# A change to a kernel

A Trainium2 kernel in raw Bass. Each change is traced through the code before it is run; then its result is given, and at the end why.

## The inputs

From the reference program:

~~~python
kernel_name = 'mk_gnn_preln_d1_gnn_r64_26ff06'
~~~

The reference program's inputs, by name, type and shape:

~~~text
x: float32 [100000, 64]
src: int32 [25000]
dst: int32 [25000]
edge_attr_4: float32 [25000, 4]
L0_gnn_deg_hist: float32 [11]
L0_gnn_weight: float32 [1, 64, 64]
L0_gnn_W_e: float32 [3, 64]
L0_gnn_b_e: float32 [64]
L0_gnn_W_pre: float32 [192, 64]
L0_gnn_b_pre: float32 [64]
L0_gnn_W_post: float32 [832, 64]
L0_gnn_b_post: float32 [64]
L0_gnn_W_ih: float32 [192, 64]
L0_gnn_W_hh: float32 [192, 64]
L0_gnn_b_ih: float32 [192]
L0_gnn_b_hh: float32 [192]
~~~

## The kernel

This version passes the check below. Parts that the changes do not touch are left out, as marked.

~~~python
import concourse.bass as bass
from concourse import mybir
from contextlib import ExitStack
NODES, C, EDGES = 100000, 64, 25000
P = 128
BLOCKS = 25
GROUPS = 32
ROWS = P * GROUPS
STRIDE = (NODES - ROWS) // (BLOCKS - 1)
CHUNKS = 4
GC = GROUPS // CHUNKS
TILES = 8
EB = P * TILES
HALF = EB // 2
LAST_TILES = -(-(EDGES - (BLOCKS - 1) * EB) // P)
TH = TILES // 2
ALL_TILES = BLOCKS * TILES
EDGES_PADDED = BLOCKS * EB
RC = EDGES_PADDED // P
OUT_OF_RANGE = 1 << 20
BIG = 1.5e38
EPS = 1e-5
PARTS = 3
AR = 5
KEEP_ROW = PARTS * PARTS * AR
PER_STEP = 29
# ... lines 27 to 37 left out
class At:
    def __init__(self, j, off):
        self.j, self.off = j, off
    def times(self, per, plus=0):
        c = per * self.off + plus
        return c if self.j is None else self.j * (2 * per) + c
    def pair(self, per):
        c = per * (self.off // 2 + 1)
        return c if self.j is None else self.j * per + c
    def next(self, n=1):
        return At(self.j, self.off + n)
    @property
    def par(self):
        return self.off % 2
# ... lines 52 to 55 left out
def gnn_kernel(nc, x, gidx, keys, key_b, attr_r, by_row, by_channel, biases, b_pre, deg_hist, ident, out):
    f32, bf16, i32 = mybir.dt.float32, mybir.dt.bfloat16, mybir.dt.int32
    ALU, ACT, AX = mybir.AluOpType, mybir.ActivationFunctionType, mybir.AxisListType.X
    ctx = ExitStack()
    with ctx:
# ... lines 61 to 66 left out
        cnt_rows = nc.dram_tensor("cnt_rows", (P, RC), f32, kind="Internal").ap()
# ... lines 68 to 74 left out
        SIDX = sb("SIDX", [P, ALL_TILES], i32)
        COEFS = sb("COEFS", [P, ALL_TILES, 4])
        ID = sb("ID", [P, P])
# ... lines 78 to 91 left out
        X = [sb(f"X{i}", [P, GROUPS, C]) for i in range(2)]
        XN = [sb(f"XN{i}", [P, GROUPS, C]) for i in range(2)]
        OUT = sb("OUT", [P, GROUPS, C])
# ... lines 95 to 105 left out
        SSQ = sb("SSQ", [P, GROUPS + 2 * TILES])
        VAR = sb("VAR", [P, GROUPS + 2 * TILES])
        RSTD = sb("RSTD", [P, GROUPS + 2 * TILES])
        IX = [sb(f"IX{i}", [P, 2 * TILES], i32) for i in range(2)]
# ... lines 110 to 117 left out
        VTS = sb("VTS", [P, EB])
        H = sb("H", [P, HALF])
        CAP = sb("CAP", [P, HALF])
        S = sb("S", [P, EB])
        MX = [sb(f"MX{i}", [P, EB]) for i in range(2)]
        MS = sb("MS", [P, TILES, 2 * C])
        M2 = sb("M2", [P, TILES, C])
        MST = sb("MST", [P, EB])
        T1 = sb("T1", [P, TH, 2 * C])
        OS = sb("OS", [P, TH, C])
        HOT = sb("HOT", [P, EB])
        RZ = sb("RZ", [P, TILES, 2 * C])
# ... lines 130 to 134 left out
        SIX = [sb(f"SIX{i}", [P, TILES], i32) for i in range(2)]
        TIN = pb("TIN", [P, 512])
        TOUT = pb("TOUT", [P, 512])
        GATE = pb("GATE", [P, 4, 512])
        EP = pb("EP", [P, EB])
        EPT = EP[:, :].rearrange("p (t c) -> p t c", c=2 * C)
        EPW = EP[:, :].rearrange("p (t c) -> p t c", c=4 * C)
        KEYS = sb("KEYS", [P, 4, RC], i32)
        KL, NL, KR, PR = (KEYS[:, k, :] for k in range(4))
        spare = XN[1][:, :, :].rearrange("p g c -> p (g c)")
        AR_IN = spare[:, 0:4 * RC].rearrange("p (k c) -> p k c", k=4)
        W0 = sb("W0", [P, ALL_TILES])
        W1 = sb("W1", [P, ALL_TILES])
        W2 = sb("W2", [P, ALL_TILES])
# ... lines 149 to 156 stand in the diff
        CARRY = sb("CARRY", [1, P + 1])
        LAST = sb("LAST", [P, 1])
        CNT_R = sb("CNT_R", [P, RC])
        CNT_T = sb("CNT_T", [RC // 2, 2, P])
        AE = spare[:, 4 * RC:(4 + AR) * RC].rearrange("p (k c) -> p k c", k=AR)
        APART = X[1][:, :, :].rearrange("p g c -> p (g c)").bitcast(bf16)[:, 0:PARTS * AR * RC]\
            .rearrange("p (i k c) -> p i k c", i=PARTS, k=AR)
        ONE = sb("ONE", [P, 1])
# ... lines 165 to 173 left out
        WAUP = sb("WAUP", [AR, PARTS, C], bf16)
# ... lines 175 to 179 left out
        BPART = sb("BPART", [1, PARTS, 4 * C], bf16)
# ... lines 181 to 184 left out
        LG = sb("LG", [P, ALL_TILES])
        ILG = sb("ILG", [P, ALL_TILES])
        NOEDGE = sb("NOEDGE", [P, 8])
        M1D = sb("M1D", [C, 2, C])
        names = """index_loaded setup_loaded ident_loaded zeroed flags_made iota_made logs_ready split_saved split_loaded
            prep prep_ready cnt_saved cnt_loaded weights_ready chain chain_act tables_ready
            x_loaded0 x_loaded1 stored0 stored1 blocks_final att_loaded0 att_loaded1
            td_done td_copied gates_done sig_r sig_z t_u tanh_d y_ready to_done out_done
# ... lines 193 to 201 stand in the diff
        def rows(t, start):
            return t[bass.ds(start, ROWS), :].rearrange("(p g) c -> p g c", p=P)
        loads = [
            (CHP[:, :], by_channel), (ROWP[:, :], by_row), (DH[:, :], deg_hist.partition_broadcast(P)),
            (BIHH[:, :], biases), (WAU[AR - 1:AR, :], b_pre), (KEYS[:, :, :], keys), (AR_IN[:, :, :], attr_r), (KB, key_b),
        ]
        SETUP_LOADS = 16 * len(loads)
# ... lines 209 to 215 left out
        def _(sp):
            sp.dma_start(GIDX[:, :], gidx).then_inc(q["index_loaded"], 16)
            sp.dma_start(X[0][:, :, :], rows(x, 0)).then_inc(x_loaded[0], 16)
            sp.dma_start(ID[:, :], ident).then_inc(q["ident_loaded"], 16)
            for to, of in loads:
                sp.dma_start(to, of).then_inc(q["setup_loaded"], 16)
            sp.wait_ge(q["flags_made"], 1)
            sp.dma_start(wau_rows, WAUP[:, :, :]).then_inc(q["split_saved"], 16)
            sp.wait_ge(q["flags_made"], 2)
            sp.dma_start(bias_rows, BPART[:, :, :]).then_inc(q["split_saved"], 16)
# ... lines 226 to 231 stand in the diff
            sp.wait_ge(q["zeroed"], 1)
            n = 0
            for j in range(PARTS):
                for i in range(PARTS):
                    at = (j * PARTS + i) * AR
                    sp.dma_start(WAUG[at:at + AR, 0:C], wau_rows[:, j, :]).then_inc(q["split_loaded"], 16)
                    n += 1
            for a in range(2):
                sp.dma_start(SBIAS[0:PARTS, a, :], bias_rows[0, :, :]).then_inc(q["split_loaded"], 16)
# ... lines 241 to 244 left out
            def load_attributes(b):
                start = b.times(EB)
                start = start if isinstance(start, int) else sp.snap(start)
                wait(sp, q["qk_done"], b.next(-1).times(2))
                for j in range(PARTS):
                    sp.dma_start(ATT[b.par][j * PARTS * AR:(j + 1) * PARTS * AR, :], attr_flat[:, bass.ds(start, EB)])\
                        .then_inc(att_loaded[b.par], 16)
                sp.dma_start(ATT[b.par][KEEP_ROW:KEEP_ROW + 1, :], keep_flat[:, bass.ds(start, EB)])\
                    .then_inc(att_loaded[b.par], 16)
            def load_next(i):
                then = i.next().times(STRIDE)
                then = then if isinstance(then, int) else sp.snap(then)
                sp.dma_start(X[1 - i.par][:, :, :], rows(x, then)).then_inc(x_loaded[1 - i.par], 16)
                load_attributes(i.next())
            def step(i, more=True):
                here = i.times(STRIDE)
                here = here if isinstance(here, int) else sp.snap(here)
                if more:
                    load_next(i)
                if i.j is not None or i.off > 0:
                    sp.wait_ge(stored[1 - i.par], i.next(-1).pair(16))
                    sp.sem_inc(q["blocks_final"], 1)
                sp.wait_ge(q["out_done"], i.times(CHUNKS, CHUNKS))
# ... lines 268 to 283 stand in the diff
                step(At(j, 3))
            step(At(None, BLOCKS - 1), more=False)
            sp.wait_ge(stored[0], At(None, BLOCKS - 1).pair(16))
            sp.sem_inc(q["blocks_final"], 1)
        @block.gpsimd
        def _(pool):
            pool.memset(ATT[0][:, :], 0.0)
# ... lines 291 to 297 left out
            pool.memset(CARRY[:, :], 0.0)
            pool.memset(ONE[:, :], 1.0).then_inc(q["zeroed"], 1)
            pool.wait_ge(q["zeroed"], 1)
            pool.affine_select(out=SELK[:, :], in_=SELK[:, :], compare_op=ALU.not_equal, fill=1.0, base=-KEEP_ROW,
                               pattern=[[0, P]], channel_multiplier=1)
            pool.iota(IDX[:, :], pattern=[[1, RC]], base=0, channel_multiplier=RC,
                      allow_small_or_imprecise_dtypes=True)
            pool.iota(LATEC[:, 1:2], pattern=[[1, 1]], base=2 * STRIDE, channel_multiplier=STRIDE,
# ... lines 306 to 308 left out
            def seen(sem, count):
                wait(pool, sem, count)
                pool.sem_inc(q["count_seen"], 1)
            FIRST = 5
            def gather(b, part):
                if part == 0:
                    at = b.times(2 * TILES)
                    at = at if isinstance(at, int) else pool.snap(at)
                    pool.tensor_copy(IX[b.par][:, :], GIDX[:, bass.ds(at, 2 * TILES)]).then_inc(q["gather_index"], 1)
                    if b.j is not None or b.off > 1:
                        keep_x(b.next(-2))
                        seen(q["xd_kept"], b.times(1, -1))
                    seen(q["gather_index"], b.times(1, 1))
                for t in range(TILES)[:FIRST] if part == 0 else range(TILES)[FIRST:]:
                    for w in range(2):
                        pool.indirect_dma_start(
                            XG[b.par][:, t, w, :], None, x,
                            bass.IndirectOffsetOnAxis(IX[b.par][:, 2 * t + w:2 * t + w + 1], 0),
                            bounds_check=bound, oob_is_err=False).then_inc(gathered[b.par], 16)
            def keep_x(b):
                pool.tensor_copy(XD[b.par][:, :, :], XG[b.par][:, :, 0, :]).then_inc(q["xd_kept"], 1)
            def centre_edges(b):
                seen(q["edge_means_ready"], b.times(1, 1))
                wait_h = b.times(1)
                if not (isinstance(wait_h, int) and wait_h <= 0):
                    seen(q["h_kept"], wait_h)
                pool.tensor_tensor(EC[:, :, :, :].rearrange("p t w c -> p (t w) c"),
                                   XG[b.par][:, :, :, :].rearrange("p t w c -> p (t w) c"),
                                   spread(MEAN[:, E0:E1], C), ALU.subtract).then_inc(q["ec_ready"], 1)
            def centre_rows(b):
                seen(q["row_means_ready"], b.times(1, 1))
                wait_td = b.next(-1).times(CHUNKS)
                if not (isinstance(wait_td, int) and wait_td <= 0):
                    seen(q["td_done"], wait_td)
                pool.tensor_tensor(XN[b.par][:, :, :], X[b.par][:, :, :], spread(MEAN[:, 0:E0], C), ALU.subtract)\
                    .then_inc(q["xc_ready"], 1)
            def finish(b, tiles=TILES):
# ... lines 346 to 349 left out
                pool.tensor_tensor(RES[b.par][:, 0:tiles, :], DG[:, 0:tiles, :], XD[b.par][:, 0:tiles, :], ALU.add)\
                    .then_inc(q["res_done"], 1)
                seen(q["res_done"], b.times(1, 1))
            def scatter(b, final=False, tiles=TILES):
                at = b.times(TILES)
                at = at if isinstance(at, int) else pool.snap(at)
                pool.tensor_copy(SIX[b.par][:, :], SIDX[:, bass.ds(at, TILES)]).then_inc(q["scatter_index"], 1)
                seen(q["scatter_index"], b.times(1, 1))
                seen(q["blocks_final"], BLOCKS if final else b.times(1, 2))
# ... lines 359 to 364 left out
            def send(b, tiles):
                number = b.times(1)
                number = number if isinstance(number, int) else pool.snap(number)
                with pool.If(any_late > 0):
# ... lines 369 to 373 left out
            def step(i, rows=True, more=True, ends=True):
                if ends:
                    finish(i.next(-2))
                if more:
                    gather(i.next(2), 0)
                else:
                    keep_x(i)
                if rows:
                    centre_edges(i.next())
                    centre_rows(i.next())
                if ends:
# ... lines 385 to 396 stand in the diff
            pool.wait_ge(q["any_late"], 1)
            any_late = pool.value_load(LATE[0:1, BLOCKS:BLOCKS + 1], min_val=0, max_val=1)
            with pool.Fori(0, (BLOCKS - 5) // 2) as j:
                step(At(j, 2))
                step(At(j, 3))
            step(At(None, BLOCKS - 3))
            step(At(None, BLOCKS - 2), more=False)
            before_last, last = At(None, BLOCKS - 2), At(None, BLOCKS - 1)
            finish(At(None, BLOCKS - 3))
            scatter(At(None, BLOCKS - 3))
# ... lines 407 to 411 left out
            with pool.If(any_late > 0):
                for par in range(2):
                    pool.wait_ge(scattered[par], 16 * TILES * ((BLOCKS + 1 - par) // 2))
                with pool.Fori(0, BLOCKS) as b:
                    at = pool.snap(b * TILES)
                    pool.tensor_copy(SIX[0][:, :], SIDX[:, bass.ds(at, TILES)]).then_inc(q["park_index"], 1)
                    pool.dma_start(RES[0][:, :, :].rearrange("p t c -> p (t c)"),
                                   parked[bass.ds(b, 1), :, :].rearrange("a p c -> p (a c)")).then_inc(q["park_loaded"], 16)
                    pool.wait_ge(q["park_index"], b + 1)
                    pool.sem_inc(q["count_seen"], 1)
                    pool.wait_ge(q["park_loaded"], b * 16 + 16)
                    pool.sem_inc(q["count_seen"], 1)
                    rows_to_out(SIX[0], RES[0], q["park_done"])
                    pool.wait_ge(q["park_done"], b * (16 * TILES) + 16 * TILES)
                    pool.sem_inc(q["count_seen"], 1)
            with pool.Else():
                pool.wait_ge(scattered[0], 16 * (TILES * ((BLOCKS + 1) // 2 - 1) + LAST_TILES))
                pool.wait_ge(scattered[1], 16 * TILES * (BLOCKS // 2))
        @block.vector
        def _(dve):
            done = [0]
            base = [At(None, 0), 0]
            def chained(ins):
                ins.then_inc(q["chain"], 1)
                done[0] += 1
            def settle():
                dve.wait_ge(q["chain"], base[0].times(PER_STEP, base[1] + done[0]))
            def link(ins):
                chained(ins)
                settle()
            made = {}
# ... lines 443 to 450 stand in the diff
                xg = XG[b.par][:, :, :, :].rearrange("p t w c -> p (t w) c")
                making("sum_e", dve.tensor_reduce(SUM[:, E0:E1], xg, AX, ALU.add))
            def edge_means(b):
                after("sum_e")
                ts(MEAN[:, E0:E1], SUM[:, E0:E1], 1.0 / C, None, ALU.mult).then_inc(q["edge_means_ready"], 1)
            def row_sums(b):
                dve.wait_ge(x_loaded[b.par], b.pair(16))
                making("sum", dve.tensor_reduce(SUM[:, 0:E0], X[b.par][:, :, :], AX, ALU.add))
            def row_means(b):
                after("sum")
                ts(MEAN[:, 0:E0], SUM[:, 0:E0], 1.0 / C, None, ALU.mult).then_inc(q["row_means_ready"], 1)
            def edge_squares(b):
                dve.wait_ge(q["edge_squares"], b.times(1, 1))
                making("ssq_e", dve.tensor_reduce(SSQ[:, E0:E1], ESQ[:, :, :], AX, ALU.add))
            def row_squares(b):
# ... lines 466 to 472 stand in the diff
                wait(dve, q["xn_scaled"], b.times(CHUNKS - SCALED // GC))
                making("rstd", dve.reciprocal(RSTD[:, :], VAR[:, :]))
            def normalise(b):
                after("rstd")
                xn = XN[b.par][:, 0:SCALED, :]
                tt(xn, xn, spread(RSTD[:, 0:SCALED], C), ALU.mult).then_inc(q["xn_done"], 1)
            def coefficients(b):
                at = b.times(TILES)
                at = at if isinstance(at, int) else dve.snap(at)
                making("coef", ts(COEF[b.par][:, :, :], COEFS[:, bass.ds(at, TILES), :], 1.0, None, ALU.mult))
            def weights(b):
                after("coef")
                rs = RSTD[:, E0:E1].rearrange("p (t w) -> p t w", w=2)
                making("rw", tt(RW[:, :, :], rs, spread(COEF[b.par][:, :, 3], 2), ALU.mult))
            def weighted(b):
                after("rw")
                wait(dve, q["vt_done"], b.times(2))
                stt(V[:, :, :].rearrange("p t (w c) -> p t w c", w=2), EC[:, :, :, :], 0.0, spread(RW[:, :, :], C),
                    ALU.max, ALU.mult).then_inc(q["norm_done"], 1)
            def keep_h(b):
                stt(HO[b.par][:, :, 0:C], EC[:, :, 0, :], 0.0,
                    spread(RSTD[:, E0:E1].rearrange("p (t w) -> p t w", w=2)[:, :, 0], C), ALU.max, ALU.mult)\
                    .then_inc(q["h_kept"], 1)
            def reset_n(i, c):
                dve.wait_ge(q["sig_r"], i.times(CHUNKS, c + 1))
                dve.wait_ge(q["gates_done"], i.times(4 * CHUNKS, 4 * c + 3))
                making("t", stt(T[:, :], GATE[:, 2, :], DB[:, 2:3], SR[c % 2][:, :], ALU.add, ALU.mult))
            def input_n(i, c):
                after("t")
                dve.wait_ge(q["gates_done"], i.times(4 * CHUNKS, 4 * c + 4))
                wait(dve, q["tanh_d"], i.times(CHUNKS, c - 1))
                tt(U[c % 2][:, :], T[:, :], GATE[:, 3, :], ALU.add).then_inc(q["t_u"], 1)
            def mix_less(i, c):
                dve.wait_ge(q["tanh_d"], i.times(CHUNKS, c + 1))
                making("d", tt(D[:, :], HT[c % 2][:, :], NN[c % 2][:, :], ALU.subtract))
            def mix_times(i, c):
                after("d")
                dve.wait_ge(q["sig_z"], i.times(CHUNKS, c + 1))
                making("d", tt(D[:, :], D[:, :], SZ[c % 2][:, :], ALU.mult))
            def mix_plus(i, c):
                after("d")
                wait(dve, q["to_done"], i.times(CHUNKS, c - 1))
                tt(Y[c % 2][:, :], D[:, :], NN[c % 2][:, :], ALU.add).then_inc(q["y_ready"], 1)
            def add_x(i, c):
                dve.wait_ge(q["to_done"], i.times(CHUNKS, c + 1))
                if c == 0 and (i.j is not None or i.off > 0):
                    dve.wait_ge(stored[1 - i.par], i.next(-1).pair(16))
# ... lines 520 to 530 stand in the diff
                m0 = -BIG if first else MX[i.par if h else 1 - i.par][:, before:before + 1]
                dve.tensor_tensor_scan(S[:, cols], EP[:, HALF:EB], H[:, :], s0, ALU.mult, ALU.add)
                dve.tensor_tensor_scan(MX[i.par][:, cols], CAP[:, :], EP[:, 0:HALF], m0, ALU.min, ALU.max)\
                    .then_inc(q["scan_done"], 1)
            def means(i):
                dve.wait_ge(q["st_done"], i.times(1, 1))
                wait(dve, q["t2_done"], i.times(2))
                tt(MS[:, :, :], EPT, spread(COEF[i.par][:, :, 0], P), ALU.mult).then_inc(q["ms_read"], 1)
            def means_squared(i):
                dve.wait_ge(q["ms_read"], i.times(1, 1))
                making("m2", tt(M2[:, :, :], MS[:, :, 0:C], MS[:, :, 0:C], ALU.mult))
            def variances(i):
                after("m2")
                making("v", tt(MS[:, :, C:P], MS[:, :, C:P], M2[:, :, :], ALU.subtract))
            def variances_up(i):
                after("v")
                ts(MS[:, :, C:P], MS[:, :, C:P], 0.0, EPS, ALU.max, ALU.add).then_inc(q["v_ready"], 1)
            def post_scaled(b, h):
                tiles = slice(TH * h, TH * h + TH)
                dve.wait_ge(q["o_done"], b.times(2, h + 1))
                t1 = T1[:, :, :].rearrange("p t (k c) -> p t k c", k=2)
                making("t1", tt(t1, EPW[:, :, C:3 * C].rearrange("p t (k c) -> p t k c", k=2),
                                spread(COEF[b.par][:, tiles, 1:3], C), ALU.mult))
            def post_sum(b, h):
                after("t1")
                making("os", tt(OS[:, :, :], T1[:, :, 0:C], T1[:, :, C:P], ALU.add))
            def post_id(b, h):
                tiles = slice(TH * h, TH * h + TH)
                after("os")
                tt(HO[b.par][:, tiles, C:P], OS[:, :, :], EPW[:, :, 0:C], ALU.add).then_inc(q["od_done"], 1)
            def edge_reset_n(b, h):
                tiles = slice(TH * h, TH * h + TH)
                dve.wait_ge(q["sig_g"], b.times(2, h + 1))
                making("tg", tt(TG[:, :, :], EPW[:, :, 2 * C:3 * C], RZ[:, tiles, 0:C], ALU.mult))
            def edge_input_n(b, h):
                tiles = slice(TH * h, TH * h + TH)
                after("tg")
                tt(UG[:, tiles, :], TG[:, :, :], EPW[:, :, 3 * C:4 * C], ALU.add).then_inc(q["gru_u"], 1)
            def edge_mix_less(b, tiles=TILES):
                dve.wait_ge(q["tanh_g"], b.times(2, 2 if tiles == TILES else 1))
                wait(dve, q["res_done"], b.times(1))
                t = slice(0, tiles)
                making("dg", tt(DG[:, t, :], HO[b.par][:, t, 0:C], NG[:, t, :], ALU.subtract))
            def edge_mix_times(b, tiles=TILES):
                t = slice(0, tiles)
                after("dg")
                making("dg", tt(DG[:, t, :], DG[:, t, :], RZ[:, t, C:P], ALU.mult))
            def edge_mix_plus(b, tiles=TILES):
                t = slice(0, tiles)
                after("dg")
                tt(DG[:, t, :], DG[:, t, :], NG[:, t, :], ALU.add).then_inc(q["mix_done"], 1)
            def step(i, new=True, old=True):
# ... lines 583 to 661 left out
            b0 = At(None, 0)
            row_sums(b0)
            row_means(b0)
            dve.wait_ge(q["setup_loaded"], SETUP_LOADS)
            dve.wait_ge(q["prep"], 1)
            copy(QW[0:C, 0:C], GATE[0:C, 1, 0:C])
            ts(QW[0:C, C:P], GATE[0:C, 1, 0:C], -1.0, None, ALU.mult)
            copy(QW[C:P, 0:C], GATE[C:P, 1, C:P])
            ts(QW[C:P, C:P], GATE[C:P, 1, C:P], -1.0, None, ALU.mult)
            copy(M1D[:, 0, :], GATE[0:C, 2, 0:C])
            copy(M1D[:, 1, :], GATE[0:C, 2, 0:C])
            copy(WAU[0:4, :], GATE[0:4, 3, 0:C])
            tt(BROW[:, 0:2 * C], BIR[:, 0:2 * C], BHR[:, 0:2 * C], ALU.add)
            copy(BROW[:, 2 * C:3 * C], BHR[:, 2 * C:3 * C])
            link(copy(BROW[:, 3 * C:4 * C], BIR[:, 2 * C:3 * C]))
            tt(BROW[:, 0:2 * C], BROW[:, 0:2 * C], EP[0:1, 0:2 * C], ALU.add)
            tt(BROW[:, 3 * C:4 * C], BROW[:, 3 * C:4 * C], EP[0:1, 2 * C:3 * C], ALU.add)
            dve.wait_ge(q["logs_ready"], 1)
            link(dve.tensor_reduce(AVG[:, :], LDH[:, :], AX, ALU.add))
            link(ts(AVG[:, :], AVG[:, :], 1.0 / 11, None, ALU.mult))
            dve.reciprocal(IAVG[:, :], AVG[:, :])
            link(dve.reciprocal(NOEDGE[:, 4:5], NOEDGE[:, 3:4]))
            tt(NOEDGE[:, 1:2], NOEDGE[:, 3:4], IAVG[:, :], ALU.mult)
            link(tt(NOEDGE[:, 2:3], NOEDGE[:, 4:5], AVG[:, :], ALU.mult))
            link(tt(NOEDGE[:, 2:3], NOEDGE[:, 2:3], NOEDGE[:, 1:2], ALU.mult))
            link(ts(NOEDGE[:, 1:3], NOEDGE[:, 1:3], EPS ** 0.5, None, ALU.mult))
            link(dve.memset(NOEDGE[:, 0:1], EPS ** 0.5))
            dve.sem_inc(q["prep_ready"], 1)
            for i in range(PARTS):
                link(copy(WAUP[:, i, :], WAU[:, :] if i == 0 else WAUR[:, :]))
                if i < PARTS - 1:
                    link(tt(WAUR[:, :], WAU[:, :] if i == 0 else WAUR[:, :], WAUP[:, i, :], ALU.subtract))
            dve.sem_inc(q["flags_made"], 1)
            for i in range(PARTS):
                link(copy(BPART[:, i, :], BROW[:, :] if i == 0 else BRES[:, :]))
                if i < PARTS - 1:
                    link(tt(BRES[:, :], BROW[:, :] if i == 0 else BRES[:, :], BPART[:, i, :], ALU.subtract))
            dve.sem_inc(q["flags_made"], 1)
            dve.wait_ge(q["iota_made"], 1)
            copy(W2[:, :], KR[:, :])
# ... lines 702 to 719 stand in the diff
                    r = slice(C * h, C * h + C)
                    tt(DW[r, g, r], TIN[r, C * g:C * g + C], WHH2[r, C * g:C * g + C], ALU.add)
                copy(SW[C:P, C * g:C * g + C], WIH2[C:P, C * g:C * g + C])
                tt(SW[0:C, C * g:C * g + C], TIN[0:C, C * g:C * g + C], WHH2[0:C, C * g:C * g + C], ALU.add)
            for h in range(2):
                r = slice(C * h, C * h + C)
                copy(DW[r, 2, r], WHH2[r, 2 * C:3 * C])
                copy(DW[r, 3, r], TIN[r, 2 * C:3 * C])
            copy(SW[0:C, 2 * C:3 * C], WHH2[0:C, 2 * C:3 * C])
            copy(SW[0:C, 3 * C:4 * C], TIN[0:C, 2 * C:3 * C])
# ... lines 730 to 765 stand in the diff
            dve.wait_ge(q["split_loaded"], 16 * 11)
            link(copy(WAUG[:, C:P], WAUG[:, 0:C]))
            link(ts(WAUG[:, C:P], WAUG[:, 0:C], -1.0, None, ALU.mult))
            dve.wait_ge(q["prep"], 6)
            copy(W0[:, 0:RC // 2], GATE[:, 0, 0:RC // 2])
            link(copy(W0[:, RC // 2:RC], GATE[:, 0, P:P + RC // 2]))
            dve.sem_inc(q["prep_ready"], 1)
            copy(COEFS[:, :, 3], EW[:, :])
            dve.reciprocal(COEFS[:, :, 0], W0[:, :])
            dve.wait_ge(q["logs_ready"], 2)
            dve.reciprocal(ILG[:, :], LG[:, :])
            link(ts(COEFS[:, :, 1], LG[:, :], IAVG[:, 0:1], None, ALU.mult))
            link(ts(ILG[:, :], ILG[:, :], AVG[:, 0:1], None, ALU.mult))
            link(tt(COEFS[:, :, 2], ILG[:, :], COEFS[:, :, 1], ALU.mult))
            dve.sem_inc(q["tables_ready"], 1)
# ... lines 781 to 794 stand in the diff
                    step(At(j, 2 + k))
            base[0] = At(None, BLOCKS - 1)
            step(At(None, BLOCKS - 1), new=False)
            last = At(None, BLOCKS - 1)
            add_x(last, 3)
            post_scaled(last, 0)
            post_sum(last, 0)
# ... lines 802 to 808 left out
        def _(act):
# ... lines 810 to 813 left out
            act_on(LDH[:, :], DH[:, :], ACT.Ln, bias=ONE[:, 0:1])
            act_on(NOEDGE[:, 3:4], ONE[:, :], ACT.Ln, bias=ONE[:, 0:1]).then_inc(q["logs_ready"], 1)
# ... lines 816 to 820 left out
            def row_squares(b):
                act.wait_ge(q["xc_ready"], b.times(1, 1))
                wait(act, q["var_ready"], b.times(1))
                act_on(SQ[:, :, :], XN[b.par][:, :, :], ACT.Square).then_inc(q["row_squares"], 1)
# ... lines 825 to 838 left out
            def take_h(i, c):
# ... lines 840 to 842 left out
                act_on(HT[c % 2][:, :], TIN[:, :], ACT.Relu).then_inc(q["td_copied"], 1)
            def gates_rz(i, c):
                act.wait_ge(q["gates_done"], i.times(4 * CHUNKS, 4 * c + 1))
                wait(act, q["t_u"], i.times(CHUNKS, c - 1))
                act_on(SR[c % 2][:, :], GATE[:, 0, :], ACT.Sigmoid, bias=DB[:, 0:1]).then_inc(q["sig_r"], 1)
                act.wait_ge(q["gates_done"], i.times(4 * CHUNKS, 4 * c + 2))
                wait(act, q["y_ready"], i.times(CHUNKS, c - 1))
                act_on(SZ[c % 2][:, :], GATE[:, 1, :], ACT.Sigmoid, bias=DB[:, 1:2]).then_inc(q["sig_z"], 1)
# ... lines 851 to 854 left out
            def messages(i, h):
# ... lines 856 to 859 left out
                act_on(CAP[:, :], EP[:, HALF:EB], ACT.Copy, scale=2 * BIG, bias=-BIG).then_inc(q["qk_evac"], 1)
            def edge_gates_rz(b, h):
# ... lines 862 to 864 left out
                act_on(RZ[:, tiles, :], EPW[:, :, 0:2 * C], ACT.Sigmoid).then_inc(q["sig_g"], 1)
            def edge_gate_n(b, h):
                tiles = slice(TH * h, TH * h + TH)
                act.wait_ge(q["gru_u"], b.times(2, h + 1))
                act_on(NG[:, tiles, :], UG[:, tiles, :], ACT.Tanh).then_inc(q["tanh_g"], 1)
            def halves_out(b, to, turned, read, copied, halves=2):
                for h in range(halves):
                    act.wait_ge(turned, b.times(2, h + 1))
                    wait(act, read, b.times(2))
                    cols = slice(HALF * h, HALF * h + HALF)
                    act_on(to[:, cols], EP[:, cols], ACT.Copy).then_inc(copied, 1)
# ... lines 876 to 879 left out
            def take_ho(b, halves=2):
                halves_out(b, HOT, q["t3_done"], q["g_done"], q["t3_copied"], halves)
            def step(i, new=True, old=True):
                p, n = i.next(-1), i.next()
                take_h(i, 1)
                messages(i, 0)
                gate_n(i, 0)
                gates_rz(i, 1)
                scale_rows(i, 2)
                take_h(i, 2)
                gate_n(i, 1)
                scale_rows(i, 3)
                messages(i, 1)
                gates_rz(i, 2)
                if new:
                    edge_squares(n)
                take_h(i, 3)
                if new:
                    row_squares(n)
                gate_n(i, 2)
                if old:
                    take_ho(p)
                    edge_gates_rz(p, 0)
                roots(i, new)
                gates_rz(i, 3)
                if old:
                    edge_gate_n(p, 0)
                    edge_gates_rz(p, 1)
                if new:
                    take_h(n, 0)
                gate_n(i, 3)
                if old:
                    edge_gate_n(p, 1)
                take_moments(i)
# ... lines 914 to 921 stand in the diff
            take_h(At(None, 0), 0)
            gates_rz(At(None, 0), 0)
            take_v(At(None, 0))
            step(At(None, 0), old=False)
            step(At(None, 1))
            with act.Fori(0, (BLOCKS - 3) // 2) as j:
                step(At(j, 2))
                step(At(j, 3))
            last = At(None, BLOCKS - 1)
            step(last, new=False)
# ... lines 932 to 935 left out
        def _(pe):
            mm, tr = pe.matmul, pe.transpose
# ... lines 938 to 940 left out
            mm(GATE[:, 1, 0:P], WT2[:, :, :].rearrange("k a c -> k (a c)"),
               WPRE[:, 0:2, :].rearrange("k a c -> k (a c)"), start=True, stop=True)
            mm(GATE[0:C, 2, 0:C], WP0[:, :], WT2[:, 0, :], start=True, stop=True)
            mm(GATE[0:4, 3, 0:C], WET[:, :], WPRE[:, 2, :], start=True, stop=True)
            mm(EP[0:1, 0:3 * C], BPC[:, :], WIH2[0:C, :], start=True, stop=True).then_inc(q["prep"], 1)
            pe.wait_ge(q["prep_ready"], 1)
            mm(TIN[:, 0:3 * C], M1D[:, :, :].rearrange("k a c -> k (a c)"), WIH2[0:C, :], start=True, stop=True)
            for k in range(3):
# ... lines 949 to 961 stand in the diff
            tr(GATE[:, 0, P:P + half], CNT_T[:, 1, :], ID[0:half, 0:half]).then_inc(q["prep"], 1)
            pe.wait_ge(q["weights_ready"], 1)
            def rows_in(i, c):
                if c < SCALED // GC:
                    pe.wait_ge(q["xn_done"], i.times(1, 1))
                else:
                    pe.wait_ge(q["xn_scaled"], i.times(CHUNKS - SCALED // GC, c - SCALED // GC + 1))
                wait(pe, q["td_copied"], i.times(CHUNKS, c))
                for k in range(4):
                    g = GC * c + 2 * k
                    last = tr(TIN[:, P * k:P * k + P], XN[i.par][:, g:g + 2, :].rearrange("p g c -> p (g c)"), ID[:, :])
                last.then_inc(q["td_done"], 1)
            def gates(i, c, which=(0, 1, 2, 3)):
                pe.wait_ge(q["td_copied"], i.times(CHUNKS, c + 1))
                for g in which:
                    free = (q["sig_r"], q["sig_z"], q["t_u"], q["t_u"])[g]
                    wait(pe, free, i.times(CHUNKS, c))
                    mm(GATE[:, g, :], DW[:, g, :], HT[c % 2][:, :], start=True, stop=True).then_inc(q["gates_done"], 1)
            def rows_out(i, c):
                pe.wait_ge(q["y_ready"], i.times(CHUNKS, c + 1))
                wait(pe, q["out_done"], i.times(CHUNKS, c))
                for k in range(4):
                    last = tr(TOUT[:, P * k:P * k + P], Y[c % 2][:, P * k:P * k + P], ID[:, :])
                last.then_inc(q["to_done"], 1)
            def tiles_turned(of, done_, tiles=TILES):
                for t in range(tiles):
                    last = tr(EPT[:, t, :], of[:, t, :], ID[:, :])
# ... lines 989 to 998 left out
            def messages(i, h):
                if h == 0:
                    pe.wait_ge(q["vt_copied"], i.times(2, 1))
                    pe.wait_ge(att_loaded[i.par], i.pair(16 * (PARTS + 1)))
# ... lines 1003 to 1005 left out
                cols = slice(HALF * h, HALF * h + HALF)
                att = ATT[i.par][:, cols]
                mm(EP[:, 0:HALF], QW[:, :], VTS[:, cols], start=True, stop=False)
# ... lines 1009 to 1011 left out
                mm(EP[:, HALF:EB], SELK[:, :], att, start=True, stop=True).then_inc(q["qk_done"], 1)
            def post(b, h, scans):
# ... lines 1014 to 1016 left out
                for t in range(TH):
                    cols = slice(HALF * h + P * t, HALF * h + P * t + P)
# ... lines 1019 to 1033 left out
            def edge_gates(b, h):
                if h:
                    pe.wait_ge(q["gru_u"], b.times(2, 1))
                for a in range(2):
# ... lines 1038 to 1041 left out
                    for t in (2 * a, 2 * a + 1):
                        cols = slice(HALF * h + P * t, HALF * h + P * t + P)
                        last = mm(EPW[:, t, :], HOT[:, cols], SW[:, :], start=False, stop=t % 2 == 1, skip_group_check=True)
                last.then_inc(q["g_done"], 1)
            def step(i, new=True, old=True):
                p, n = i.next(-1), i.next()
                rows_in(i, 1)
                messages(i, 0)
                gates(i, 1)
                if old:
                    post(p, 0, i)
                rows_in(i, 2)
                rows_out(i, 0)
                messages(i, 1)
                gates(i, 2)
                if old:
                    post(p, 1, i)
                rows_in(i, 3)
                rows_out(i, 1)
                turn_sums(i)
                gates(i, 3, (0, 1))
                if old:
                    turn_ho(p, i)
                gates(i, 3, (2,))
                if old:
                    edge_gates(p, 0)
                gates(i, 3, (3,))
                if old:
                    edge_gates(p, 1)
                rows_out(i, 2)
                if new:
                    rows_in(n, 0)
                    gates(n, 0, (0, 1))
                turn_moments(i)
                if new:
                    gates(n, 0, (2, 3))
                    turn_v(n)
                rows_out(i, 3)
# ... lines 1080 to 1141 left out
~~~

## The check

Each version is built for the chip and then run in the instruction-level simulator with its race detector on. The run must end, and the outputs must be finite and agree with the reference within bounds. A version can fail by a data race, a semaphore race, a deadlock, NaN or inf, wrong values, a read of memory that it has not written, or a refusal by the build. The simulator fills memory that was never written with NaN and refuses most reads of bytes that still belong to an earlier tile. The race detector takes semaphore waits and drains, with what follows from them, as order. Queue order serves between TensorE's matmuls and transposes, except in the row-tile case below; on another engine it does not order a compute instruction's write after an earlier compute instruction's read, whatever the distance. It also counts as data races, when nothing orders them, two engines on one PSUM bank and 32-partition quadrant, reads included; two matmuls from different row tiles of one tiling mode into one bank and quadrant; and two Pool instructions in which different Q7 cores both read or both write the same 16 partitions, the cores being counted from each operand's start partition. A wait on an engine's compute instruction covers its earlier compute instructions. Most reads of SBUF or PSUM bytes last written under another tensor's name are refused, padding included.

## Change 1, to the kernel above

~~~diff
--- before.py
+++ after.py
@@ -149,8 +149,8 @@
         LATE = sb("LATE", [1, BLOCKS + 1], i32)
         LATEC = sb("LATEC", [BLOCKS, 4])
         LATEI = sb("LATEI", [BLOCKS, 1], i32)
-        unused = OUT[0:BLOCKS, :, :].rearrange("p g c -> p (g c)")
-        KB, KBF = unused[:, 0:EB].bitcast(i32), unused[:, EB:2 * EB]
+        KB = HOT[0:BLOCKS, :].bitcast(i32)
+        KBF = RZ[0:BLOCKS, :, :].rearrange("p t c -> p (t c)")
         IDX = sb("IDX", [P, RC])
         KEEP = sb("KEEP", [P, RC], bf16)
         LOC = sb("LOC", [P, RC])
@@ -193,9 +193,7 @@
             edge_means_ready row_means_ready xc_ready ec_ready edge_squares row_squares var_ready sd_ready xn_done xn_scaled norm_done h_kept xd_kept
             vt_done vt_copied qk_done qk_evac scan_done st_done ms_read v_ready std_ready
             t2_done t2_copied o_done od_done t3_done t3_copied g_done sig_g gru_u tanh_g mix_done res_done
-            gathered0 gathered1 scattered0 scattered1
-            late_made late_saved late_loaded any_late park_loaded park_index park_done
-            gather_index scatter_index count_seen""".split()
+            gathered0 gathered1 scattered0 scattered1 late_made late_saved late_loaded any_late park_loaded park_index park_done gather_index scatter_index count_seen""".split()
         q = {n: sem(n) for n in names}
         x_loaded, stored, att_loaded, gathered, scattered = (
             [q[n + "0"], q[n + "1"]] for n in ("x_loaded", "stored", "att_loaded", "gathered", "scattered"))
@@ -226,6 +224,11 @@
             sp.wait_ge(q["flags_made"], 3)
             sp.dma_start(keep_rows, KEEP[:, :]).then_inc(q["split_saved"], 16)
             sp.wait_ge(q["flags_made"], 4)
+            sp.dma_start(cnt_rows, CNT_R[:, :]).then_inc(q["cnt_saved"], 16)
+            sp.wait_ge(q["cnt_saved"], 16)
+            counts = cnt_rows.rearrange("p c -> (p c)").rearrange("(a t p) -> t a p", a=2, p=P)
+            sp.dma_start(CNT_T[:, :, :], counts).then_inc(q["cnt_loaded"], 16)
+            sp.wait_ge(q["flags_made"], 5)
             sp.dma_start(attr_rows.rearrange("k p c -> p k c"), APART[:, :, :, :].rearrange("p i k c -> p (i k) c"))\
                 .then_inc(q["split_saved"], 16)
             sp.wait_ge(q["split_saved"], 64)
@@ -268,16 +271,11 @@
                 sp.dma_start(rows(out, here), OUT[:, :, :]).then_inc(stored[i.par], 16)
             load_attributes(At(None, 0))
             load_next(At(None, 0))
-            sp.wait_ge(q["flags_made"], 5)
-            sp.dma_start(cnt_rows, CNT_R[:, :]).then_inc(q["cnt_saved"], 16)
-            sp.wait_ge(q["cnt_saved"], 16)
-            counts = cnt_rows.rearrange("p c -> (p c)").rearrange("(a t p) -> t a p", a=2, p=P)
-            sp.dma_start(CNT_T[:, :, :], counts).then_inc(q["cnt_loaded"], 16)
+            step(At(None, 0), more=False)
             sp.wait_ge(q["late_made"], 1)
             sp.dma_start(late_cell, LATEI[:, :]).then_inc(q["late_saved"], 16)
             sp.wait_ge(q["late_saved"], 16)
             sp.dma_start(LATE[0:1, 0:BLOCKS], late_cell.rearrange("b a -> a b")).then_inc(q["late_loaded"], 16)
-            step(At(None, 0), more=False)
             step(At(None, 1))
             with sp.Fori(0, (BLOCKS - 3) // 2) as j:
                 step(At(j, 2))
@@ -385,12 +383,12 @@
                     scatter(i.next(-2))
                 if more:
                     gather(i.next(2), 1)
-            for b in range(2):
-                for part in range(2):
-                    gather(At(None, b), part)
-                if b == 0:
-                    centre_edges(At(None, 0))
-                    centre_rows(At(None, 0))
+            gather(At(None, 0), 0)
+            centre_rows(At(None, 0))
+            gather(At(None, 0), 1)
+            centre_edges(At(None, 0))
+            gather(At(None, 1), 0)
+            gather(At(None, 1), 1)
             step(At(None, 0), ends=False)
             step(At(None, 1), ends=False)
             pool.wait_ge(q["tables_ready"], 1)
@@ -443,8 +441,8 @@
             def making(name, ins):
                 chained(ins)
                 made[name] = done[0]
-            def after(name):
-                dve.wait_ge(q["chain"], base[0].times(PER_STEP, base[1] + made[name]))
+            def after(*names):
+                dve.wait_ge(q["chain"], base[0].times(PER_STEP, base[1] + max(made[name] for name in names)))
             tt, ts, stt, copy = dve.tensor_tensor, dve.tensor_scalar, dve.scalar_tensor_tensor, dve.tensor_copy
             def edge_sums(b):
                 dve.wait_ge(gathered[b.par], b.pair(16 * 2 * TILES))
@@ -466,7 +464,7 @@
                 dve.wait_ge(q["row_squares"], b.times(1, 1))
                 making("ssq", dve.tensor_reduce(SSQ[:, 0:E0], SQ[:, :, :], AX, ALU.add))
             def variance(b):
-                after("ssq")
+                after("ssq", "ssq_e")
                 ts(VAR[:, :], SSQ[:, :], 1.0 / C, EPS, ALU.mult, ALU.add).then_inc(q["var_ready"], 1)
             def rstd(b):
                 dve.wait_ge(q["sd_ready"], b.times(1, 1))
@@ -520,11 +518,13 @@
                 groups = slice(GC * c, GC * c + GC)
                 tt(OUT[:, groups, :].rearrange("p g c -> p (g c)"), X[i.par][:, groups, :].rearrange("p g c -> p (g c)"),
                    TOUT[:, :], ALU.add).then_inc(q["out_done"], 1)
-            def scan(i, h):
-                cols = slice(HALF * h, HALF * h + HALF)
+            def scan_wait(i, h):
                 dve.wait_ge(q["qk_evac"], i.times(2, h + 1))
                 wait(dve, q["st_done"], i.times(1))
                 wait(dve, q["o_done"], i.next(-1).times(2))
+            def scan(i, h):
+                cols = slice(HALF * h, HALF * h + HALF)
+                scan_wait(i, h)
                 first = h == 0 and i.j is None and i.off == 0
                 before = EB - 1 if h == 0 else HALF - 1
                 s0 = 0.0 if first else S[:, before:before + 1]
@@ -702,18 +702,16 @@
             link(copy(LOC[:, :], PR[:, :]))
             link(tt(W2[:, :], W2[:, :], LOC[:, :], ALU.is_equal))
             copy(KEEP[:, :], W2[:, :]).then_inc(q["flags_made"], 1)
-            ew_r = AR_IN[:, 3, :]
-            for k in range(3):
-                tt(AE[:, k, :], AR_IN[:, k, :], ew_r, ALU.mult)
-            copy(AE[:, 3, :], ew_r)
-            link(dve.memset(AE[:, 4, :], 1.0))
-            for i in range(PARTS):
-                link(copy(APART[:, i, :, :], AE[:, :, :]))
-                if i < PARTS - 1:
-                    link(tt(AE[:, :, :], AE[:, :, :], APART[:, i, :, :], ALU.subtract))
-            dve.sem_inc(q["flags_made"], 1)
+            link(tt(W2[:, :], W2[:, :], IDX[:, :], ALU.mult))
+            link(tt(W2[:, :], IDX[:, :], W2[:, :], ALU.subtract))
+            link(dve.tensor_tensor_scan(LOC[:, :], W2[:, :], W2[:, :], 0.0, ALU.max, ALU.max))
+            copy(LAST[:, :], LOC[:, RC - 1:RC]).then_inc(q["prep_ready"], 1)
             dve.wait_ge(q["prep"], 2)
             link(tt(BV[:, :], TOUT[0:C, 0:1], BPC[:, :], ALU.add))
+            dve.sem_inc(q["prep_ready"], 1)
+            dve.wait_ge(q["prep"], 3)
+            link(copy(LG[0:1, 0:P], GATE[0:1, 0, 0:P]))
+            link(dve.tensor_tensor_scan(CARRY[:, 1:P + 1], LG[0:1, 0:P], LG[0:1, 0:P], 0.0, ALU.max, ALU.max))
             dve.sem_inc(q["prep_ready"], 1)
             for g in range(2):
                 for h in range(2):
@@ -730,36 +728,29 @@
             copy(SW[C:P, 3 * C:4 * C], WIH2[C:P, 2 * C:3 * C])
             ts(OW2[C:P, :], OW2[C:P, :], -1.0, None, ALU.mult)
             link(tt(BIC[:, 0:2], BIC[:, 0:2], BHC[:, 0:2], ALU.add))
-            link(tt(W2[:, :], W2[:, :], IDX[:, :], ALU.mult))
-            link(tt(W2[:, :], IDX[:, :], W2[:, :], ALU.subtract))
-            link(dve.tensor_tensor_scan(LOC[:, :], W2[:, :], W2[:, :], 0.0, ALU.max, ALU.max))
-            copy(LAST[:, :], LOC[:, RC - 1:RC]).then_inc(q["prep_ready"], 1)
-            dve.wait_ge(q["prep"], 3)
+            dve.wait_ge(q["prep"], 4)
             tt(DB[:, 0:2], EP[:, 0:2], BIC[:, 0:2], ALU.add)
             copy(DB[:, 2:3], BHC[:, 2:3])
             link(tt(DB[:, 3:4], EP[:, 2:3], BIC[:, 2:3], ALU.add))
             dve.sem_inc(q["weights_ready"], 1)
-            dve.wait_ge(q["prep"], 4)
-            link(copy(LG[0:1, 0:P], GATE[0:1, 0, 0:P]))
-            link(dve.tensor_tensor_scan(CARRY[:, 1:P + 1], LG[0:1, 0:P], LG[0:1, 0:P], 0.0, ALU.max, ALU.max))
-            dve.sem_inc(q["prep_ready"], 1)
+            dve.wait_ge(q["prep"], 5)
+            link(copy(LAST[:, :], TOUT[:, 0:1]))
+            link(stt(W2[:, :], LOC[:, :], LAST[:, 0:1], IDX[:, :], ALU.max, ALU.subtract))
+            ts(CNT_R[:, :], W2[:, :], -1.0, 1.0, ALU.mult, ALU.add).then_inc(q["flags_made"], 1)
             edge_sums(b0)
             edge_means(b0)
-            dve.wait_ge(q["prep"], 5)
-            link(copy(LAST[:, :], TIN[:, 0:1]))
-            link(stt(W2[:, :], LOC[:, :], LAST[:, 0:1], IDX[:, :], ALU.max, ALU.subtract))
-            ts(CNT_R[:, :], W2[:, :], -1.0, 1.0, ALU.mult, ALU.add).then_inc(q["flags_made"], 1)
-            copy(W0[:, :], KL[:, :])
-            link(copy(W1[:, :], NL[:, :]))
-            link(tt(W1[:, :], W0[:, :], W1[:, :], ALU.is_equal))
-            link(stt(W1[:, :], W1[:, :], float(OUT_OF_RANGE), W0[:, :], ALU.mult, ALU.add))
-            link(copy(SIDX[:, :], W1[:, :]))
-            link(copy(KBF, KB))
-            link(dve.tensor_reduce(LATEC[:, 0:1], KBF, AX, ALU.max))
-            link(tt(LATEC[:, 2:3], LATEC[:, 0:1], LATEC[:, 1:2], ALU.is_ge))
-            copy(LATEI[:, :], LATEC[:, 2:3]).then_inc(q["late_made"], 1)
+            ew_r = AR_IN[:, 3, :]
+            for k in range(3):
+                tt(AE[:, k, :], AR_IN[:, k, :], ew_r, ALU.mult)
+            copy(AE[:, 3, :], ew_r)
+            link(dve.memset(AE[:, 4, :], 1.0))
+            for i in range(PARTS):
+                link(copy(APART[:, i, :, :], AE[:, :, :]))
+                if i < PARTS - 1:
+                    link(tt(AE[:, :, :], AE[:, :, :], APART[:, i, :, :], ALU.subtract))
+            dve.sem_inc(q["flags_made"], 1)
+            row_squares(b0)
             edge_squares(b0)
-            row_squares(b0)
             variance(b0)
             rstd(b0)
             normalise(b0)
@@ -781,14 +772,23 @@
             coefficients(b0)
             weights(b0)
             weighted(b0)
-            dve.wait_ge(q["late_loaded"], 16)
-            dve.tensor_reduce(LATE[:, BLOCKS:BLOCKS + 1], LATE[:, 0:BLOCKS - 2], AX, ALU.max).then_inc(q["any_late"], 1)
             base[1] = done[0]
             step(At(None, 0), old=False)
+            copy(W0[:, :], KL[:, :])
+            link(copy(W1[:, :], NL[:, :]))
+            link(tt(W1[:, :], W0[:, :], W1[:, :], ALU.is_equal))
+            link(stt(W1[:, :], W1[:, :], float(OUT_OF_RANGE), W0[:, :], ALU.mult, ALU.add))
+            link(copy(SIDX[:, :], W1[:, :]))
+            link(copy(KBF, KB))
+            link(dve.tensor_reduce(LATEC[:, 0:1], KBF, AX, ALU.max))
+            link(tt(LATEC[:, 2:3], LATEC[:, 0:1], LATEC[:, 1:2], ALU.is_ge))
+            copy(LATEI[:, :], LATEC[:, 2:3]).then_inc(q["late_made"], 1)
             at_one = base[1] + done[0]
             base[:] = [At(None, 1), at_one - PER_STEP]
             step(At(None, 1))
             assert done[0] == PER_STEP, done[0]
+            dve.wait_ge(q["late_loaded"], 16)
+            dve.tensor_reduce(LATE[:, BLOCKS:BLOCKS + 1], LATE[:, 0:BLOCKS - 2], AX, ALU.max).then_inc(q["any_late"], 1)
             with dve.Fori(0, (BLOCKS - 3) // 2) as j:
                 for k in range(2):
                     base[0] = At(j, 2 + k)
@@ -914,8 +914,8 @@
                 if new:
                     gates_rz(n, 0)
                     take_v(n)
+            row_squares(At(None, 0))
             edge_squares(At(None, 0))
-            row_squares(At(None, 0))
             roots(At(None, -1), cur=False)
             act.wait_ge(q["prep_ready"], 5)
             act_on(LG[:, :], W0[:, :], ACT.Ln, bias=ONE[:, 0:1]).then_inc(q["logs_ready"], 1)
@@ -949,13 +949,13 @@
                 last = mm(TOUT[0:C, 0:1], STDW[:, k, :], NOEDGE[0:C, k:k + 1], start=k == 0, stop=k == 2)
             last.then_inc(q["prep"], 1)
             pe.wait_ge(q["prep_ready"], 2)
+            mm(GATE[0:1, 0, 0:P], LAST[:, :], ID[:, :], start=True, stop=True).then_inc(q["prep"], 1)
+            pe.wait_ge(q["prep_ready"], 3)
             for g in range(3):
                 last = mm(EP[:, g:g + 1], WIHD[:, g, :, :].rearrange("k a c -> k (a c)"), BV[:, :], start=True, stop=True)
             last.then_inc(q["prep"], 1)
-            pe.wait_ge(q["prep_ready"], 3)
-            mm(GATE[0:1, 0, 0:P], LAST[:, :], ID[:, :], start=True, stop=True).then_inc(q["prep"], 1)
             pe.wait_ge(q["prep_ready"], 4)
-            mm(TIN[:, 0:1], CARRY[0:1, 0:P], ONE[0:1, 0:1], start=True, stop=True).then_inc(q["prep"], 1)
+            mm(TOUT[:, 0:1], CARRY[0:1, 0:P], ONE[0:1, 0:1], start=True, stop=True).then_inc(q["prep"], 1)
             pe.wait_ge(q["cnt_loaded"], 16)
             half = RC // 2
             tr(GATE[:, 0, 0:half], CNT_T[:, 0, :], ID[0:half, 0:half])
~~~

### Trace

1. Hunks in order.
 - KB moves from OUT to HOT[0:25], and KBF to RZ[0:25].
 - The semaphore name list is only re-wrapped.
 - SP: the CNT_R/CNT_T DMAs move ahead of the attr DMA, behind `flags_made` 4. The attr DMA now waits for 5.
 - SP: `step(At(None, 0), more=False)` precedes the late DMAs.
 - Pool: centre_rows(0) sits between the two parts of gather 0, and centre_edges(0) precedes gather 1.
 - `after` takes several names, variance waits for ssq and ssq_e, and scan_wait is split out of scan.
 - DVE prologue: the W2/LOC/LAST work moves to directly behind the KEEP copy, CARRY moves earlier, the AE split moves later, and the SIDX/LATE work moves behind step 0. any_late moves behind step 1.
 - ACT: row_squares comes before edge_squares.
 - PE: the LAST product is prep 3, the EP products are prep 4, and CARRY goes to TOUT as prep 5.

2. KB in HOT. The setup DMA writes HOT[0:25], and DVE `link(copy(KBF, KB))` reads it after step 0 under the same tensor name. `setup_loaded` was waited for early. The next writer of HOT is ACT take_ho(0) in step 1, behind `t3_done`. The lines of turn_ho are left out, but its input HO is filled by post_id, `od_done`, which DVE issues in step 1, after the settled link. RZ's next writer, edge_gates_rz(0), reads products of HOT and so comes later still. HOT is 1024 f32 and RZ is 8*128 = 1024, so the shapes agree.

3. SP counts. flags_made: WAUP 1, BPART 2, KEEP 3, CNT_R 4, AE 5. SP waits for 3, 4 and 5 in that order, and `split_saved` reaches 4*16 = 64. CNT_T feeds the PE transposes behind `cnt_loaded` 16. X[1], which holds APART, is loaded by load_next(0) only after the wait for 64. These counts agree.

4. SP step 0 ahead of the late DMAs: can it stop? It waits for out_done 4. The tail's `add_x(last, 3)` suggests that chunk 3 of block 0 is added in DVE step 1; lines 583 to 661 are left out. DVE reaches step 1 after late_made without waiting for late_loaded, so SP gets its 4, stores, finds late_made at 1, and goes on to step 1, which loads block 2. DVE waits for late_loaded only after step 1. Pool waits for any_late after its own step 1, by which point the centring of block 2 has been issued. Nothing printed forms a cycle.

5. SIDX is now written after step 0. Its first Pool read is scatter(0) in step(At(j, 2)), behind `pool.wait_ge(q["any_late"], 1)`, which DVE raises after the linked SIDX copy. That ordering holds.

6. PE and DVE handshake.
 - prep_ready: 1 after NOEDGE, 2 by the LAST copy, 3 after BV, 4 after CARRY, 5 after the W0 counts.
 - PE waits for 2, 3 and 4 before the LAST, EP and CARRY products, and those give prep 3, 4 and 5.
 - DVE waits for 2, 3, 4 and 5 before reading TOUT, GATE, EP and TOUT.
 - TOUT[0:C,0:1] was read by the linked BV, settled before prep_ready 3, so the CARRY product does not meet that read. DVE reads TIN for DW meanwhile, which is another bank.
 - GATE bank 0 is rewritten by the transpose after prep_ready 4, past the linked LG copy.
 - LAST is rewritten after prep 5, past PE's read of it.
 - ACT's wait for prep_ready 5 keeps the first gates behind the W0 copies.

7. Pool prologue. row_means_ready needs only x_loaded, so gather(0, 1) is issued. DVE edge_sums(0) then finds 16*16 and edge_means follows. XN[1], which holds AR_IN and AE, is written first by centre_rows(1), behind row_means_ready 2, which DVE gives in step 0 after the linked AE operations.

8. Chain counts. `base[1] = done[0]` precedes step 0; the final assertion on PER_STEP implies that step resets done. The late links extend done past step 0, and `at_one` is read after them, so step 1 starts at (at_one - 29) + 29 = at_one. Loop trip j=0 starts at at_one + 29. These agree. any_late is not chained, so the 29 stands.

9. Neighbours in the moved DVE block. The new sequence is:
 `link(tt(W2[:, :], W2[:, :], LOC[:, :], ALU.is_equal))`
 `copy(KEEP[:, :], W2[:, :]).then_inc(q["flags_made"], 1)`
 `link(tt(W2[:, :], W2[:, :], IDX[:, :], ALU.mult))`
 The first is settled. The copy reads all of W2 and is not chained; its only increment is flags_made. The third writes all of W2. Is there a wait between the copy and that write? `link` calls chained(ins) and only then settle(), so its wait falls after the writing instruction. Nothing stands between them. IDX needs no further wait, since iota_made was waited for earlier.

10. Did something separate them before? In the old order the AE block came next, with `link(dve.memset(AE[:, 4, :], 1.0))` and more links, whose settles cover the earlier copy. Moving that block away removes those waits. The DVE queue starts instructions in order, but under the check queue order on this engine does not order a write after an earlier read. The Trainium skill's Vector engine page likewise calls the DRAIN between DVE operations a start-to-start gap and not a fence. So the KEEP copy's read of W2 and the multiply's write of W2 are unordered, on every schedule, since both are straight prologue code.

11. The remaining new neighbours. The second W2 operation follows a settle, and so does the scan. `copy(LAST, LOC)` is followed by the BV link, and LOC is not rewritten. The late W0 overwrite comes after logs_ready 2 and many settles, so its earlier readers, ACT's Ln and the reciprocal, are covered. None of these adds a fault.

12. Weighing. The handshakes, the counters and the moved KB hold as printed. One fault is certain and early: the write of W2 directly behind the unsettled KEEP copy that reads it, on the vector engine with no wait. The forecast is that the race detector reports a write-after-read on W2.

Verdict before the run: it fails with a data race (chance of passing: 6 in 100).

### Result

The version passed the check.

## Why change 1 passed

A near version failed with a data race:

~~~text
RaceCondition: Single-core race (core 0)
READ(SSQ) without proper synchronization with prior op WRITE(SSQ) which is DVE instruction #81, but this READ is only synchronized with DVE instructions through #80.
Prior Instruction I-983 : DVE TensorReduce wait:S[edge_squares]>=1 out=[dt.float32@SSQ_set+32:[[48, 128], [1, 16]]] in=[dt.float32@ESQ_set:[[1024, 128], [64, 16], [1, 64]]] op=AluOpType.add axis=AxisListType.X  update:S[chain]++1
[cut]
~~~

From that version to this one:

~~~diff
--- before.py
+++ after.py
@@ -442,6 +442,6 @@
                 chained(ins)
                 made[name] = done[0]
-            def after(name):
-                dve.wait_ge(q["chain"], base[0].times(PER_STEP, base[1] + made[name]))
+            def after(*names):
+                dve.wait_ge(q["chain"], base[0].times(PER_STEP, base[1] + max(made[name] for name in names)))
             tt, ts, stt, copy = dve.tensor_tensor, dve.tensor_scalar, dve.scalar_tensor_tensor, dve.tensor_copy
             def edge_sums(b):
@@ -465,5 +465,5 @@
                 making("ssq", dve.tensor_reduce(SSQ[:, 0:E0], SQ[:, :, :], AX, ALU.add))
             def variance(b):
-                after("ssq")
+                after("ssq", "ssq_e")
                 ts(VAR[:, :], SSQ[:, :], 1.0 / C, EPS, ALU.mult, ALU.add).then_inc(q["var_ready"], 1)
             def rstd(b):
~~~

Change 1 has `row_squares(b0)` before `edge_squares(b0)`, on ACT as well as on DVE. The two reductions fill `SSQ[:, 0:E0]` and `SSQ[:, E0:E1]`, and `variance` reads `SSQ[:, :]`. With edges first, the old `after("ssq")` named the later reduction, and its wait covered both. Rows first makes `ssq_e` the later one.

The near version kept the single name. Its message shows the result: the read of SSQ is synchronized through DVE instruction #80, while I-983, the reduction of ESQ into SSQ from element 32 for 16, is #81. The message therefore states the rule: being earlier on the DVE queue does not make a write visible to a later read. The skill's Vector engine page says the same, since the DRAIN does not make a same-engine read-after-write safe.

Here `after("ssq", "ssq_e")` waits for the larger count, which covers both, because a wait on an engine's compute instruction covers its earlier compute instructions. It holds in either order.

The semaphore handshakes and the move of KB into HOT hold as the trace counted them. Why the detector accepts the W2 pair of steps 9 and 10 is not pinned by any message.

On a chip. No chip run of this version is shown, and a pass in the simulator leaves that open.

The trace in hindsight. Steps 9 and 10 led to a wrong forecast. The link before `copy(KEEP[:, :], W2[:, :])` and the lack of a wait before the in-place multiply were read correctly, and the pass has that very pair. The check's wording on a write after an earlier read supports the suspicion, but the run reported nothing there. The DRAIN passage that step 10 leaned on is measured for read-after-write, not for a write behind a read. The printed code does not explain the silence. Step 12 built its certain fault and its forecast of a write-after-read report on that finding, and the forecast was false.

The place that no step visited is `after("ssq", "ssq_e")`. Step 1 lists it with the ACT swap, and no later step asks why a second name became necessary. Following the two `making` calls in their new order against `ts(VAR[:, :], SSQ[:, :]` would have shown the real risk and its closure. Step 11's statements hold, but its list of the remaining new neighbours leaves this pair out.

To carry over. When a change swaps two DVE producers whose reader waits on only one chain count, check that the count waited for is the later of the two, for every slice that the reader takes.
